# A change to a kernel

A Trainium2 kernel in Tile for eight cores. Each change is traced through the code before it is run; then its result is given, and at the end why.

## The inputs

From the reference program:

~~~python
kernel_name = 'mk_conv_seq_d2_conv_nchw256_44b6dc'
~~~

The reference program's inputs, by name, type and shape, before any split over the cores:

~~~text
x: bfloat16 [4, 256, 56, 56]
L0_conv_w_theta: bfloat16 [128, 256]
L0_conv_b_theta: bfloat16 [128]
L0_conv_w_phi: bfloat16 [128, 256]
L0_conv_b_phi: bfloat16 [128]
L0_conv_w_g: bfloat16 [128, 256]
L0_conv_b_g: bfloat16 [128]
L0_conv_w_rec: bfloat16 [256, 128]
L0_conv_b_rec: bfloat16 [256]
L0_conv_bn_gamma: bfloat16 [256]
L0_conv_bn_beta: bfloat16 [256]
L0_conv_bn_mean: bfloat16 [256]
L0_conv_bn_var: bfloat16 [256]
L1_conv_in_proj_w1: bfloat16 [1024, 256]
L1_conv_conv_w1: bfloat16 [512, 4]
L1_conv_conv_b1: bfloat16 [512]
L1_conv_x_proj_w1: bfloat16 [48, 512]
L1_conv_dt_proj_w1: bfloat16 [512, 16]
L1_conv_dt_proj_b1: bfloat16 [512]
L1_conv_A_log1: bfloat16 [512, 16]
L1_conv_D1: bfloat16 [512]
L1_conv_out_proj_w1: bfloat16 [256, 512]
L1_conv_in_proj_w2: bfloat16 [1024, 256]
L1_conv_conv_w2: bfloat16 [512, 4]
L1_conv_conv_b2: bfloat16 [512]
L1_conv_x_proj_w2: bfloat16 [48, 512]
L1_conv_dt_proj_w2: bfloat16 [512, 16]
L1_conv_dt_proj_b2: bfloat16 [512]
L1_conv_A_log2: bfloat16 [512, 16]
L1_conv_D2: bfloat16 [512]
L1_conv_out_proj_w2: bfloat16 [256, 512]
L1_conv_cat_conv_w: bfloat16 [256, 512]
L1_conv_cat_conv_b: bfloat16 [256]
~~~

## The kernel

This version passes the check below. Parts that the changes do not touch are left out, as marked.

~~~python
import numpy as np
import concourse.bass as bass
import concourse.tile as tile
from concourse import mybir
from concourse.kernels import custom_comms
BF = mybir.dt.bfloat16
F16 = mybir.dt.float16
F32 = mybir.dt.float32
ALU = mybir.AluOpType
AF = mybir.ActivationFunctionType
AX = mybir.AxisListType
T = 14
CH = 392
N = 3136
def input_shard_spec():
    b = ("core_a", "core_b")
    return {
        "x": (b, None, None, None),
        "L0_conv_w_rec": ("hbm", None),
        "L0_conv_b_rec": ("hbm",),
        "L0_conv_bn_gamma": ("hbm",),
        "L0_conv_bn_beta": ("hbm",),
# ... lines 23 to 43 left out
def kernel(tc, ins, outs):
# ... lines 45 to 48 left out
    def dram(name, shape):
        return nc.dram_tensor(name, list(shape), BF)
    zD = dram("zD", (128, N))
    YFP = dram("YFP", (2, 128, N))
    YG = dram("YG", (2, 2, 128, N))
    OD = dram("OD", (128, N))
    OG = dram("OG", (8, 128, N))
    UDm = [dram(f"UDm{i}", (4, 56, 7, 4, 128)) for i in range(2)]
    YDm = [dram(f"YDm{i}", (4, 56, 7, 4, 128)) for i in range(2)]
    DTP = [dram(f"DTP{k}", (4, 8, 4, 32, 4, 56)) for k in range(2)]
# ... lines 59 to 61 left out
    ):
        tab_d = nc.inline_tensor(_tables())
        tab = cst.tile([128, 128 + 7 + 119 + 119], BF, name="tab")
# ... lines 65 to 69 left out
        hA = [ph.tile([128, 2, 512], F32, name=f"hA{k}") for k in range(2)]
        P0 = ph.tile([128, 2, 512], F32, name="P0")
        P1 = ph.tile([128, 2, 512], F32, name="P1")
        hb = [hA[0][:, 0, :], hA[0][:, 1, :], hA[1][:, 0, :]]
        PS = hA[1][:, 1, :]
        ring = [P0, P1, hA[0], hA[1]]
        rn = [0]
        def work():
            rn[0] += 1
            return ring[rn[0] % 4]
        evac_n = [0]
        def evac(o, i):
            evac_n[0] += 1
            if evac_n[0] % 2:
                nc.scalar.copy(o, i)
            else:
                nc.vector.tensor_copy(o, i)
        main = tc.sbuf_pool(name="main", bufs=1)
        mw = main.__enter__()
        ones = mw.tile([1, CH], BF, name="ones392")
        nc.vector.memset(ones[:], 1.0)
        uT = cst.tile([128, 2, 59, 28], BF, name="uT")
        nc.vector.memset(uT[:, :, 0:3, :], 0.0)
        Rt = [mw.tile([128, 8, 224], BF, name=f"R{k}") for k in range(3)]
        Wb = [mw.tile([126, 14, 4, 119], BF, name=f"W{k}") for k in range(2)]
        mt = [[mw.tile([126, 2, 4, 128], BF, name=f"m{c}_{k}") for k in range(2)] for c in range(4)]
# ... lines 96 to 101 left out
        WT = [None, None]
        def weights_load(i):
            n = str(i + 1)
            L = {}
            def wl():
                return mw.tile([128, 1024], BF, name="wl", tag="wl", bufs=3)
            L["wx"] = wl()[:].rearrange("p (b f) -> p b f", b=4)
            wsrc = L1["in_proj_w" + n].rearrange("(b p) f -> p b f", p=128)
            nc.scalar.dma_start(L["wx"], wsrc[:, 0:4])
            L["wz"] = wl()[:].rearrange("p (b f) -> p b f", b=4)
            nc.scalar.dma_start(L["wz"], wsrc[:, 4:8])
            L["wo"] = wl()[:].rearrange("p (b d) -> p b d", b=2)
            nc.scalar.dma_start(L["wo"], L1["out_proj_w" + n].rearrange("(b p) d -> p b d", p=128))
            L["xp"] = mw.tile([48, 512], BF, name="xp")
            nc.scalar.dma_start(L["xp"][:], L1["x_proj_w" + n][:, :])
            L["dtw"] = mw.tile([128, 4, 16], BF, name="dtw")
            nc.scalar.dma_start(L["dtw"][:], L1["dt_proj_w" + n].rearrange("(b p) r -> p b r", p=128))
            L["sm"] = sm = mw.tile([128, 4, 7], BF, name="sm")
            nc.gpsimd.dma_start(sm[:, :, 0:4], L1["conv_w" + n].rearrange("(b p) k -> p b k", p=128))
            L["cbr"] = mw.tile([1, 512], BF, name="cbl")
            nc.gpsimd.dma_start(L["cbr"][:], L1["conv_b" + n][:].unsqueeze(0))
            nc.gpsimd.dma_start(sm[:, :, 6:7], L1["D" + n].rearrange("(b p) -> p b", p=128).unsqueeze(2))
            L["ar"] = ar = mw.tile([128, 32, 16], BF, name="ar")
            nc.gpsimd.memset(ar[:], 0.0)
            al = L1["A_log" + n].rearrange("(i r q) n -> r q i n", r=4, q=4)
            for r in range(4):
                for q in range(4):
                    p0 = 32 * r + q * 7
                    eng = nc.gpsimd
                    eng.dma_start(ar[p0:p0 + 7, :, :], al[r, q].unsqueeze(0).to_broadcast((7, 32, 16)))
            return L
        def weights_gen(i, L, tiles):
            W = {}
            WT[i] = W
            sm = L["sm"]
            W["cbr"] = mw.tile([1, 512], BF, name="cbr", tag="cbr", bufs=2)
            nc.gpsimd.tensor_scalar(W["cbr"][:], L["cbr"][:], 0.5, None, ALU.mult)
            smh = mw.tile([128, 4, 4], BF, name="smh")
            nc.gpsimd.tensor_scalar(smh[:], sm[:, :, 0:4], 0.5, None, ALU.mult)
            W["dD"] = mw.tile([128, 4, 128], BF, name="dD", tag="dD", bufs=2)
            WX = mw.tile([128, 2, 4, 512], BF, name="WX", tag="WX", bufs=1)
            WZ = mw.tile([128, 2, 512], BF, name="WZ", tag="WZ", bufs=1)
            W["X"], W["Z"] = WX, WZ
            ae = mw.tile([128, 32, 16], F32, name="ae")
            nc.scalar.activation(ae[:], L["ar"][:], AF.Exp)
            W["A"] = [None] * 4
            ve = nc.vector if i == 0 else nc.gpsimd
            def mkA(b):
                AS = mw.tile([128, 8, 119], BF, name="AS", tag="AS", bufs=5)
                ve.memset(AS[:], 0.0)
                ve.tensor_tensor(AS[:].rearrange("p d (s n) -> p d s n", n=17)[:, :, :, 0:16],
                                        ae[:, b * 8:b * 8 + 8, :].unsqueeze(2).to_broadcast((128, 8, 7, 16)),
                                        maskA.rearrange("p (s n) -> p s n", n=17)[:, :, 0:16].unsqueeze(1).to_broadcast((128, 8, 7, 16)),
                                        ALU.mult)
                W["A"][b] = AS
            W["mkA"] = mkA
            for b in range(4):
                dg = mw.tile([128, 4, 128], BF, name="dg", tag="dg", bufs=2)
                ve.tensor_tensor(dg[:], ident.unsqueeze(1).to_broadcast((128, 4, 128)),
                                        smh[:, b, :].unsqueeze(2).to_broadcast((128, 4, 128)), ALU.mult)
                for f in range(2):
                    ps = tiles()
                    nc.tensor.matmul(ps, L["wx"][:, b, f * 128:f * 128 + 128],
                                     dg[:].rearrange("p k d -> p (k d)"), start=True, stop=True)
                    evac(WX[:, f, :, b * 128:b * 128 + 128], ps.rearrange("p (k d) -> p k d", k=4))
                    yield
            for f in range(2):
                ps = tiles()
                for b in range(4):
                    nc.tensor.matmul(ps[:, b * 128:b * 128 + 128], L["wz"][:, b, f * 128:f * 128 + 128], ident, start=True, stop=True)
                nc.scalar.mul(WZ[:, f, :], ps, 0.5)
                yield
            ps = tiles()
            for b in range(4):
                nc.tensor.matmul(ps[:, b * 48:b * 48 + 48], L["xp"][:, b * 128:b * 128 + 128], tab[0:48, 0:48], start=True, stop=True)
            XP = mw.tile([128, 4, 48], BF, name="XP", tag="XP", bufs=1)
            evac(XP[:], ps[:, 0:192].rearrange("p (b c) -> p b c", b=4))
            yield
            ps = tiles()
            for b in range(4):
                nc.tensor.matmul(ps[0:16, b * 128:b * 128 + 128], L["dtw"][:, b, :], ident, start=True, stop=True)
            XC = mw.tile([128, 4, 119], BF, name="XC", tag="XC", bufs=1)
            nc.gpsimd.memset(XC[:], 0.0)
            for b in range(4):
                nc.gpsimd.tensor_copy(XC[:, b, :].rearrange("p (s n) -> p s n", n=17)[:, :, 0:16],
                                      XP[:, b, 32:48].unsqueeze(1).to_broadcast((128, 7, 16)))
            DT = mw.tile([17, 512], BF, name="DTW", tag="DTW", bufs=2)
            evac(DT[0:16, :], ps[0:16, :])
            nc.gpsimd.dma_start(DT[16:17, :], L1["dt_proj_b" + str(i + 1)][:].unsqueeze(0))
            W["P"], W["C"], W["DT"] = XP, XC, DT
            yield
            WO = mw.tile([128, 4, 256], BF, name="WO", tag="WO", bufs=2)
# ... lines 194 to 204 left out
        def weights(i):
            for _ in weights_gen(i, WL0, lambda: work()[:, 0, :]):
                pass
            for b in range(4):
                WT[i]["mkA"](b)
            return WT[i]
        WL0 = weights_load(0)
        with tc.sbuf_pool(name="l0", bufs=1) as l0:
            xin = ins["x"].rearrange("b c h w -> (b c) (h w)")
            xk = xin.rearrange("(k p) n -> p k n", p=128)
            xb = l0.tile([128, 2, N], BF, name="xb")
# ... lines 216 to 221 left out
            xo = l0.tile([128, N], BF, name="xo")
            nc.scalar.dma_start(xo[:], xin[bass.ds((pid % 2) * 128, 128), :])
            wpg = l0.tile([128, 2, 256], BF, name="wpg")
            nc.scalar.dma_start(wpg[:, 0, :], L0["w_phi"][:, :])
            nc.scalar.dma_start(wpg[:, 1, :], L0["w_g"][:, :])
            wth = l0.tile([128, 256], BF, name="wth")
            nc.scalar.dma_start(wth[:], L0["w_theta"][:, :])
            wrec = l0.tile([128, 128], BF, name="wrec")
            nc.scalar.dma_start(wrec[:], L0["w_rec"][:, :])
            bpg = l0.tile([1, 256], BF, name="bpg")
            nc.scalar.dma_start(bpg[:, 0:128], L0["b_phi"][:].unsqueeze(0))
            nc.scalar.dma_start(bpg[:, 128:256], L0["b_g"][:].unsqueeze(0))
            vec = l0.tile([128, 6], BF, name="vec")
            for k, nm in enumerate(("bn_var", "bn_gamma", "bn_beta", "bn_mean", "b_rec", "b_theta")):
                nc.scalar.dma_start(vec[:, k:k + 1], L0[nm][:].unsqueeze(1))
            vf = l0.tile([128, 6], F32, name="vf")
            nc.vector.tensor_copy(vf[:], vec[:])
            sd = l0.tile([128, 4], F32, name="sd")
# ... lines 240 to 242 left out
            inv = l0.tile([128, 1], F32, name="inv")
# ... lines 244 to 250 left out
            wpgT = l0.tile([128, 2, 256], BF, name="wpgT")
            nc.vector.tensor_copy(wpgT[:], ps[:, 0, :].rearrange("p (k c) -> p k c", k=2))
            wrecT = l0.tile([128, 128], BF, name="wrecT")
            nc.vector.tensor_copy(wrecT[:], ps[:, 1, 0:128])
            pg = l0.tile([112, 28, 256], BF, name="pg")
# ... lines 256 to 268 left out
            sT = l0.tile([128, 128], BF, name="sT")
# ... lines 270 to 272 left out
            V = l0.tile([128, 128], BF, name="V")
# ... lines 274 to 278 left out
            PT = l0.tile([128, 2, 128], BF, name="PT")
            nc.vector.tensor_copy(PT[:], ps[:, 0, 0:256].rearrange("p (k c) -> p k c", k=2))
            qv = l0.tile([128, 4], F32, name="qv")
# ... lines 282 to 285 left out
            for c in range(4):
# ... lines 287 to 291 left out
                tmp = l0.tile([128, 2, CH], F32, name="tmp", tag="tmp", bufs=2)
                nc.scalar.activation(tmp[:], ps[:, :, 0:CH], AF.Identity, bias=qv[:, 3:4], scale=inv[:])
                zt = l0.tile([128, 2, CH], BF, name="zt", tag="zt", bufs=2)
                sl = slice(c * 2 * CH, (c + 1) * 2 * CH)
                nc.vector.tensor_tensor(zt[:], tmp[:], xo[:, sl].rearrange("p (a b) -> p a b", a=2), ALU.add)
                nc.sync.dma_start(zD[:, sl], zt[:].rearrange("p a b -> p (a b)"))
            WT[0] = weights(0)
            ztok = l0.tile([112, 14, 256], BF, name="ztok")
            nc.sync.dma_start(ztok[:], zD[:, :].flatten().rearrange("(a p f) -> p a f", p=112, f=256))
            for g0 in range(0, 14, 4):
                nb = min(4, 14 - g0)
                ps = work()
                for f in range(2):
                    for b in range(nb):
                        nc.tensor.matmul(ps[:, f, b * 112:b * 112 + 112], ztok[:, g0 + b, f * 128:f * 128 + 128],
                                         tab[0:112, 0:112], start=True, stop=True)
                for f in range(2):
                    evac(uT[:, f, 3:59, g0 * 2:(g0 + nb) * 2], ps[:, f, 0:nb * 112].rearrange("p (s t) -> p t s", t=56))
        units = [(i, c) for i in range(2) for c in range(4)]
        st = {}
        OFF = [0, 3, 7, 10]
        mn = tc.sbuf_pool(name="mn", bufs=1)
        mnp = mn
        mn = mnp.__enter__()
        dtr = mn.tile([17, CH], BF, name="dtr", tag="dtr", bufs=1)
        nc.vector.memset(dtr[:], 1.0)
        pp = [P1[:, 0, :], P1[:, 1, :]]
        pn = [0]
        def ptile():
            pn[0] += 1
            return pp[pn[0] % 2]
        def prep(u):
            i, c = units[u]
            W = WT[i]
            d = st[u] = {}
            xs = mn.tile([128, 4, CH], BF, name="xs", tag="xs", bufs=1)
            zs = mn.tile([128, 4, CH], BF, name="zs", tag="zs", bufs=1)
            XSD = dram(f"XSD{u}", (2, 128, 4, CH))
            d["XSD"] = XSD
            for hb in range(8):
                b = hb % 4
                ps = ptile()[:, 0:CH]
                if hb < 4:
                    nc.tensor.matmul(ps, W["cbr"][:, b * 128:b * 128 + 128], ones[:], start=True, stop=False)
                    for f in range(2):
                        for tap in range(4):
                            nc.tensor.matmul(ps, W["X"][:, f, tap, b * 128:b * 128 + 128],
                                             uT[:, f, c * T + tap:c * T + tap + T, :].rearrange("p t s -> p (t s)"),
                                             start=False, stop=(f == 1 and tap == 3))
                            if tap % 2 == 1 and (f, tap) != (1, 3):
                                yield
                else:
                    for f in range(2):
                        nc.tensor.matmul(ps, W["Z"][:, f, b * 128:b * 128 + 128],
                                         uT[:, f, c * T + 3:c * T + 3 + T, :].rearrange("p t s -> p (t s)"),
                                         start=(f == 0), stop=(f == 1))
                th = mn.tile([128, CH], F32, name="th", tag="th", bufs=2)
                nc.scalar.activation(th[:], ps, AF.Tanh)
                nc.vector.scalar_tensor_tensor((xs if hb < 4 else zs)[:, b, :], th[:], 1.0, ps, ALU.add, ALU.mult)
                yield
            nc.gpsimd.dma_start(XSD[0], xs[:])
            ps = ptile()[0:16, 0:CH]
            for b in range(4):
                nc.tensor.matmul(ps, W["P"][:, b, 0:16], xs[:, b, :], start=(b == 0), stop=(b == 3))
                if b == 1:
                    yield
            nc.scalar.copy(dtr[0:16, :], ps)
            yield
            dt = mn.tile([128, 4, 7, 4, T], BF, name="dt", tag="e3", bufs=2)
            for hh in range(2):
                for k in range(2):
                    b = hh * 2 + k
                    nc.tensor.matmul(P1[:, k, 0:CH], W["DT"][:, b * 128:b * 128 + 128], dtr[:], start=True, stop=True)
                for k in range(2):
                    nc.scalar.activation(dt[:, hh * 2 + k].rearrange("p s g t -> p t (s g)"),
                                         P1[:, k, 0:CH].rearrange("p (t k) -> p t k", t=T), AF.Softplus)
                if hh == 0:
                    yield
            yield
            D = DTP[u % 2]
            for b in range(4):
                for q in range(4):
                    nc.sync.dma_start(D[b].rearrange("i r p q c -> (i r) p q c")[:, q * 7:q * 7 + 7, q, :],
                                        dt[q:128:4, b].rearrange("p s g t -> p s (g t)"))
            uu = mn.tile([128, 4, T, 28], BF, name="uu", tag="e3", bufs=2)
            for b in range(4):
                nc.gpsimd.tensor_tensor(uu[:, b], dt[:, b].rearrange("p s g t -> p t (s g)"),
                                        xs[:, b, :].rearrange("p (t k) -> p t k", t=T), ALU.mult)
            yield
            ps = ptile()[0:119, 0:CH]
            for b in range(4):
                nc.tensor.matmul(ps, W["C"][:, b, :], xs[:, b, :], start=(b == 0), stop=(b == 3))
                if b == 1:
                    yield
            cr = mn.tile([119, CH], BF, name="cr", tag="cr", bufs=1)
            nc.scalar.copy(cr[:], ps)
            d["cr"] = cr
            yield
            ps = ptile()
            for blk in range(4):
                for b in range(4):
                    nc.tensor.matmul(ps[0:98, blk * 32:blk * 32 + 32], xs[:, b, blk * 98:blk * 98 + 98],
                                     W["P"][:, b, 16:48], start=(b == 0), stop=(b == 3))
                if blk == 1:
                    yield
            bcf = mn.tile([98, 4, 32], F32, name="bcf", tag="bcf", bufs=1)
            nc.scalar.copy(bcf[:], ps[0:98, 0:128].rearrange("p (a b) -> p a b", a=4))
            bct = mn.tile([98, 4, 17], BF, name="bct", tag="bct", bufs=1)
            prod = mn.tile([98, 4, 16], F32, name="prod", tag="prod", bufs=1)
            cbs = mn.tile([98, 4, 1], F32, name="cbs", tag="cbs", bufs=1)
            nc.gpsimd.tensor_copy(bct[:, :, 0:16], bcf[:, :, 0:16])
            nc.gpsimd.tensor_tensor(prod[:], bcf[:, :, 0:16], bcf[:, :, 16:32], ALU.mult)
            nc.vector.tensor_reduce(cbs[:], prod[:], AX.X, ALU.add)
            nc.gpsimd.tensor_copy(bct[:, :, 16:17], cbs[:])
            BCD = dram(f"BCD{u}", (CH, 17))
            nc.gpsimd.dma_start(BCD.rearrange("(b p) n -> p b n", p=98), bct[:])
            d["BCD"] = BCD
            yield
            ut = mn.tile([98, 4, 512], BF, name="ut", tag="tk", bufs=1)
            uf = uu[:].rearrange("p b t k -> p b (t k)")
            for blk in range(4):
                ps = ptile()
                for b in range(4):
                    nc.tensor.matmul(ps[0:98, b * 128:b * 128 + 128], uf[:, b, blk * 98:blk * 98 + 98], ident, start=True, stop=True)
                evac2(ut[:, blk, :], ps[0:98])
                yield
            for k in range(4):
                nc.gpsimd.dma_start(UDm[i][k].rearrange("t s g e -> (t s g) e")[c * CH:(c + 1) * CH].rearrange("(b p) e -> p b e", p=98),
                                    ut[:, :, k * 128:k * 128 + 128])
            nc.gpsimd.dma_start(XSD[1], zs[:])
        def evac2(o, i):
            nc.scalar.copy(o, i)
        def wbuild(u):
            d = st[u]
            Wt = Wb[u % 2]
            o = Wt[0:119].rearrange("p t g (s n) -> p t g s n", n=17)
            crv = d["cr"][:].rearrange("p (t s g) -> p t g s", s=7, g=4)
            for g in range(4):
                nc.gpsimd.tensor_tensor(o[:, :, g, :, 16], crv[:, :, g, :],
                                        maskC[0:119].unsqueeze(1).to_broadcast((119, T, 7)), ALU.mult)
            src = d["BCD"].rearrange("(t s g) n -> s t g n", s=7, g=4)
            for s in range(7):
                nc.gpsimd.dma_start(Wt[119 + s:120 + s, :, :, s * 17:s * 17 + 17], src[s:s + 1])
        def rload(u, b):
            R = Rt[(u * 4 + b) % 3]
            st[u]["R", b] = R
            nc.gpsimd.dma_start(R[:], DTP[u % 2][b].rearrange("i r p q c -> (r p) i (q c)"))
        jn = [0]
        JOBS = []
# ... lines 441 to 443 left out
        def job(u, b, J):
            i, c = units[u]
            d = st[u]
            AS = WT[i]["A"][b]
            if J == 0:
                d["a", b] = mn.tile([119, 8, 4, 224], F16, name="a", tag="a", bufs=5)
            a = d["a", b]
            R = d["R", b]
            jp, r0, nr = JOBS[J]
            ps = [P0[:, 0, :], P0[:, 1, :]] if nr == 2 else [PS]
            for sl in range(2):
                for rh in range(nr):
                    r = r0 + rh
                    il = jp * 2 + sl
                    nc.tensor.matmul(ps[rh][0:119, sl * 224:sl * 224 + 224].rearrange("p (g q t) -> p q g t", g=4, q=4),
                                     AS[32 * r:32 * r + 28, il, :],
                                     R[32 * r:32 * r + 28, il, :].rearrange("p (q g t) -> p q g t", q=4, g=4),
                                     start=True, stop=True)
            src = P0[0:119, :, 0:448] if nr == 2 else PS[0:119, 0:448].unsqueeze(1)
            nc.scalar.activation(a[:, jp * 2:jp * 2 + 2, r0:r0 + nr, :].rearrange("p s r x -> p r s x"),
                                 src.rearrange("p r (s x) -> p r s x", s=2), AF.Exp)
        def mtile(i, c, p):
            return mt[c][(p + i) % 2]
        def uin(i, c, p):
            g0, g1 = max(2 * p - 1, 0), min(2 * p + 1, 56)
            s0 = g0 - (2 * p - 1)
            m = mtile(i, c, p)
            nc.sync.dma_start(m[119:126, s0:s0 + g1 - g0].rearrange("p t g e -> p t (g e)"),
                              UDm[i][c, g0:g1].rearrange("t s g e -> s t (g e)"))
        def yout(i, c, p):
            m = mtile(i, c, p)
            nc.sync.dma_start(YDm[i][c, 2 * p - 2:2 * p].rearrange("t s g e -> s t (g e)"),
                              m[16:119:17].rearrange("p t g e -> p t (g e)"))
        def dve(c, k, n):
            i, gt = k // 56, k % 56
            if k and gt == 0:
                m2 = mtile(i - 1, c, 28)[:, 1]
                nc.vector.tensor_copy(m2[0:119], hb[n % 3][0:119, :].rearrange("p (g e) -> p g e", g=4))
                yout(i - 1, c, 28)
            if k == 112:
                return
            p, sl = (gt + 1) // 2, (gt + 1) % 2
            m = mtile(i, c, p)[:, sl]
            if gt == 0:
                nc.gpsimd.memset(m[0:119], 0.0)
                uin(i, c, 0)
                uin(i, c, 1)
                return
            a = st[k // T]["a", c]
            av = a[:].rearrange("p i r (g q t) -> p g (i r) q t", g=4, q=4)[:, :, :, :, k % T]
            nc.vector.tensor_tensor(m[0:119].rearrange("p g (J d) -> p g J d", d=4),
                                    hb[n % 3][0:119, :].rearrange("p (g J d) -> p g J d", g=4, d=4), av, ALU.mult)
            if sl == 1:
                yout(i, c, p)
            elif gt < 55:
                uin(i, c, p + 1)
        def mm(c, k, n):
            i, gt = k // 56, k % 56
            p, sl = (gt + 1) // 2, (gt + 1) % 2
            m = mtile(i, c, p)[:, sl]
            for g in range(4):
                nc.tensor.matmul(hb[n % 3][0:119, g * 128:g * 128 + 128], Wb[(k // T) % 2][:, k % T, g, :], m[:, g, :],
                                 start=True, stop=True)
        items = []
        for K in range(8 * T + 1 + OFF[3]):
            for c in range(4):
                if 0 <= K - OFF[c] <= 8 * T:
                    items.append((c, K - OFF[c]))
        pos = {}
        seq = []
        for c, k in items:
            if k > 0:
                pos[c, k] = len(seq)
                seq.append((c, k))
        done = {}
        mmp = [0]
        def flush(n):
            while mmp[0] < len(seq):
                p = mmp[0]
                c, k = seq[p]
                if p > n + 3 or (c, k - 1) not in done:
                    return
                mm(c, k - 1, p)
                mmp[0] += 1
        def step(c, k):
            n = pos.get((c, k), -1)
            dve(c, k, n)
            done[c, k] = True
            nn[0] = max(nn[0], n)
            flush(nn[0])
        nn = [-1]
        def post(u):
            i, c = units[u]
            d = st[u]
            W = WT[i]
            yt = mn.tile([98, 4, 512], BF, name="yt", tag="tk", bufs=1)
            for k in range(4):
                nc.gpsimd.dma_start(yt[:, :, k * 128:k * 128 + 128],
                                    YDm[i][k].rearrange("t s g e -> (t s g) e")[c * CH:(c + 1) * CH].rearrange("(b p) e -> p b e", p=98))
            rl = [mn.tile([128, 4, CH], BF, name="rl", tag="rl", bufs=2) for _ in range(2)]
            for k in range(2):
                nc.gpsimd.dma_start(rl[k][:], d["XSD"][k])
            yg = mn.tile([128, 4, CH], BF, name="yg", tag="e3", bufs=2)
            yield
            yield
            yield
            for b in range(4):
                ps = ptile()[:, 0:CH]
                nc.tensor.matmul(ps, W["dD"][:, b, :], rl[0][:, b, :], start=True, stop=False)
                for blk in range(4):
                    nc.tensor.matmul(ps[:, blk * 98:blk * 98 + 98], yt[:, blk, b * 128:b * 128 + 128],
                                     tab[0:98, 0:98], start=False, stop=(blk == 3))
                nc.vector.tensor_tensor(yg[:, b, :], ps, rl[1][:, b, :], ALU.mult)
                yield
            yo = mn.tile([112, 4, 256], BF, name="yo", tag="yo", bufs=1)
            for hh in range(2):
                ps = ptile()
                for k in range(2):
                    blk = hh * 2 + k
                    n = 56 if blk == 3 else 112
                    for b in range(4):
                        nc.tensor.matmul(ps[0:n, k * 256:k * 256 + 256], yg[:, b, blk * 112:blk * 112 + n], W["O"][:, b, :],
                                         start=(b == 0), stop=(b == 3))
                    yield
                for k in range(2):
                    blk = hh * 2 + k
                    n = 56 if blk == 3 else 112
                    nc.scalar.copy(yo[0:n, blk, :], ps[0:n, k * 256:k * 256 + 256])
            dst = YFP[i].flatten().rearrange("(s t f) -> t s f", t=56, f=256)
            for blk in range(4):
                n = 2 if blk == 3 else 4
                nc.gpsimd.dma_start(dst[c * T + blk * 4:c * T + blk * 4 + n], yo[0:n * 28, blk, :])
        class Stream:
            def __init__(self):
                self.q = []
                self.acc = 0.0
            def add(self, g, rate):
                self.q.append((g, rate))
            def pull(self):
                if not self.q:
                    self.acc = 0.0
                    return
                self.acc += self.q[0][1]
                while self.q and self.acc >= 1:
                    self.acc -= 1
                    try:
                        next(self.q[0][0])
                    except StopIteration:
                        self.q.pop(0)
            def drain(self):
                for g, _ in self.q:
                    for _ in g:
                        pass
                self.q = []
        def call(*fs):
            for f, *a in fs:
                f(*a)
            yield
        def wstream():
            L = weights_load(1)
            for _ in range(6):
                yield
            for _ in weights_gen(1, L, ptile):
                yield
        S = Stream()
        S.add(prep(0), 1)
        S.drain()
        wbuild(0)
        for b in range(3):
            rload(0, b)
        for J in range(10):
            job(0, 0, J)
        jobs = {}
        def addjobs(u, b, s0, s1):
            for J in range(10):
                jobs.setdefault(s0 + J * (s1 - s0) // 10, []).append((u, b, J))
        for u in range(8):
            z = u * 56
            addjobs(u, 1, z, z + 12)
            addjobs(u, 2, z + 12, z + 28)
            addjobs(u, 3, z + 28, z + 40)
            if u < 7:
                addjobs(u + 1, 0, z + 40, z + 56)
        ET = mybir.EngineType
        man = tc.manual_schedule(engines={ET.Activation})
        man.__enter__()
        for K in range(8 * T + 1 + OFF[3]):
            u, rel = K // T, K % T
            for c in range(4):
                slot = K * 4 + c
                if c == 0 and u < 8:
                    if rel == 0 and u + 1 < 8:
                        S.add(prep(u + 1), 1.2)
                    if rel == 1:
                        rload(u, 3)
                    if u + 1 < 8:
                        if rel == 7:
                            S.drain()
                            rload(u + 1, 0)
                            if u >= 2:
                                S.add(post(u - 2), 0.7)
                            if u == 2:
                                S.add(wstream(), 1.0)
                        if rel == 9:
                            rload(u + 1, 1)
                        if rel == 12:
                            rload(u + 1, 2)
                    elif rel == 0:
                        S.add(post(5), 0.7)
                if c == 0 and u < 7 and rel == 11:
                    wbuild(u + 1)
                if K == 8 * T and c == 0:
                    S.drain()
                    S.add(post(6), 0.7)
                k = K - OFF[c]
                if 0 <= k <= 8 * T:
                    step(c, k)
                for jb in jobs.get(slot, []):
                    if jb[0] == 4 and jb[2] == 0:
                        WT[1]["mkA"](jb[1])
                    job(*jb)
                S.pull()
                if c == 3 and u == 2 and rel == 13:
                    S.drain()
        S.drain()
        S.add(post(7), 1)
        S.drain()
        man.__exit__(None, None, None)
        mnp.__exit__(None, None, None)
        main.__exit__(None, None, None)
        pairs = [[0, 1], [2, 3], [4, 5], [6, 7]]
        custom_comms.collective(tc, "AllGather", ALU.bypass, pairs, [YFP[:, :, :]], [YG[:, :, :, :]])
        with tc.sbuf_pool(name="fin", bufs=1) as fin:
            cw = fin.tile([128, 512], BF, name="cw")
            nc.scalar.dma_start(cw[:], L1["cat_conv_w"][:, :])
            cbb = fin.tile([128, 1], BF, name="cbb")
            nc.scalar.dma_start(cbb[:], L1["cat_conv_b"][:].unsqueeze(1))
            cbf = fin.tile([128, 1], F32, name="cbf")
            nc.vector.tensor_copy(cbf[:], cbb[:])
            ps = work()
            for k in range(4):
                nc.tensor.matmul(ps[:, 0, k * 128:k * 128 + 128], cw[:, k * 128:k * 128 + 128], ident, start=True, stop=True)
            CT = fin.tile([128, 4, 128], BF, name="CT")
            nc.vector.tensor_copy(CT[:], ps[:, 0, :].rearrange("p (k o) -> p k o", k=4))
            zz = fin.tile([128, N], BF, name="zz")
            nc.sync.dma_start(zz[:], zD[:, :])
            ye = fin.tile([128, 2, 2, N], BF, name="ye")
            for hf in range(2):
                for i in range(2):
                    nc.sync.dma_start(ye[:, hf, i, :], YG[hf, i])
            ob = fin.tile([128, N], BF, name="ob")
            for c in range(4):
# ... lines 696 to 708 left out
~~~

## The check

Each version is built for the chip and then run in the instruction-level simulator with its race detector on. The run must end, and the outputs must be finite and agree with the reference within bounds. A version can fail by a data race, a semaphore race, a deadlock, NaN or inf, wrong values, a read of memory that it has not written, or a refusal by the build. The simulator fills memory that was never written with NaN and refuses most reads of bytes that still belong to an earlier tile. Tile gives a tile its slot at its first write; tiles of one tag take their slots in the order in which the code first writes them, while other ready work may be reordered; a deadlock over slots is found when the kernel is built.

## Change 1, to the kernel above

~~~diff
--- before.py
+++ after.py
@@ -156,7 +156,7 @@
                 W["A"][b] = AS
             W["mkA"] = mkA
             for b in range(4):
-                dg = mw.tile([128, 4, 128], BF, name="dg", tag="dg", bufs=2)
+                dg = mw.tile([128, 4, 128], BF, name="dg", tag="dg", bufs=1)
                 ve.tensor_tensor(dg[:], ident.unsqueeze(1).to_broadcast((128, 4, 128)),
                                         smh[:, b, :].unsqueeze(2).to_broadcast((128, 4, 128)), ALU.mult)
                 for f in range(2):
@@ -324,40 +324,56 @@
             i, c = units[u]
             W = WT[i]
             d = st[u] = {}
+            A, B = P1[:, 0, :], P1[:, 1, :]
             xs = mn.tile([128, 4, CH], BF, name="xs", tag="xs", bufs=1)
             zs = mn.tile([128, 4, CH], BF, name="zs", tag="zs", bufs=1)
             XSD = dram(f"XSD{u}", (2, 128, 4, CH))
             d["XSD"] = XSD
-            for hb in range(8):
-                b = hb % 4
-                ps = ptile()[:, 0:CH]
-                if hb < 4:
-                    nc.tensor.matmul(ps, W["cbr"][:, b * 128:b * 128 + 128], ones[:], start=True, stop=False)
-                    for f in range(2):
-                        for tap in range(4):
-                            nc.tensor.matmul(ps, W["X"][:, f, tap, b * 128:b * 128 + 128],
-                                             uT[:, f, c * T + tap:c * T + tap + T, :].rearrange("p t s -> p (t s)"),
-                                             start=False, stop=(f == 1 and tap == 3))
-                            if tap % 2 == 1 and (f, tap) != (1, 3):
-                                yield
-                else:
-                    for f in range(2):
-                        nc.tensor.matmul(ps, W["Z"][:, f, b * 128:b * 128 + 128],
-                                         uT[:, f, c * T + 3:c * T + 3 + T, :].rearrange("p t s -> p (t s)"),
-                                         start=(f == 0), stop=(f == 1))
+            def silu(o, ps):
                 th = mn.tile([128, CH], F32, name="th", tag="th", bufs=2)
                 nc.scalar.activation(th[:], ps, AF.Tanh)
-                nc.vector.scalar_tensor_tensor((xs if hb < 4 else zs)[:, b, :], th[:], 1.0, ps, ALU.add, ALU.mult)
-                yield
+                return lambda: nc.vector.scalar_tensor_tensor(o, th[:], 1.0, ps, ALU.add, ALU.mult)
+            def zt(b, bank):
+                ps = bank[:, 0:CH]
+                for f in range(2):
+                    nc.tensor.matmul(ps, W["Z"][:, f, b * 128:b * 128 + 128],
+                                     uT[:, f, c * T + 3:c * T + 3 + T, :].rearrange("p t s -> p (t s)"),
+                                     start=(f == 0), stop=(f == 1))
+                return silu(zs[:, b, :], ps)
+            later = None
+            for b in range(4):
+                ps = (A, B)[b % 2][:, 0:CH]
+                nc.tensor.matmul(ps, W["cbr"][:, b * 128:b * 128 + 128], ones[:], start=True, stop=False)
+                for f in range(2):
+                    for tap in range(4):
+                        nc.tensor.matmul(ps, W["X"][:, f, tap, b * 128:b * 128 + 128],
+                                         uT[:, f, c * T + tap:c * T + tap + T, :].rearrange("p t s -> p (t s)"),
+                                         start=False, stop=(f == 1 and tap == 3))
+                        if tap % 2 == 1:
+                            yield 1
+                            if later:
+                                later()
+                                later = None
+                later = silu(xs[:, b, :], ps)
+            z0 = zt(0, A)
+            yield 1
+            later()
+            yield 1
+            z0()
+            yield 0
             nc.gpsimd.dma_start(XSD[0], xs[:])
-            ps = ptile()[0:16, 0:CH]
+            ps = B[0:16, 0:CH]
             for b in range(4):
                 nc.tensor.matmul(ps, W["P"][:, b, 0:16], xs[:, b, :], start=(b == 0), stop=(b == 3))
-                if b == 1:
-                    yield
+                if b % 2:
+                    yield 1
             nc.scalar.copy(dtr[0:16, :], ps)
-            yield
+            z1 = zt(1, A)
+            yield 1
+            z1()
+            yield 0
             dt = mn.tile([128, 4, 7, 4, T], BF, name="dt", tag="e3", bufs=2)
+            hold[0] = True
             for hh in range(2):
                 for k in range(2):
                     b = hh * 2 + k
@@ -365,60 +381,79 @@
                 for k in range(2):
                     nc.scalar.activation(dt[:, hh * 2 + k].rearrange("p s g t -> p t (s g)"),
                                          P1[:, k, 0:CH].rearrange("p (t k) -> p t k", t=T), AF.Softplus)
-                if hh == 0:
-                    yield
-            yield
+                yield 1
+                yield 0
+            hold[0] = False
             D = DTP[u % 2]
-            for b in range(4):
+            uu = mn.tile([128, 4, T, 28], BF, name="uu", tag="e3", bufs=2)
+            cr = mn.tile([119, CH], BF, name="cr", tag="cr", bufs=1)
+            d["cr"] = cr
+            def dtd(b):
+                d["dtd", b] = True
                 for q in range(4):
-                    nc.sync.dma_start(D[b].rearrange("i r p q c -> (i r) p q c")[:, q * 7:q * 7 + 7, q, :],
-                                        dt[q:128:4, b].rearrange("p s g t -> p s (g t)"))
-            uu = mn.tile([128, 4, T, 28], BF, name="uu", tag="e3", bufs=2)
-            for b in range(4):
+                    (nc.sync if q % 2 else nc.gpsimd).dma_start(
+                        D[b].rearrange("i r p q c -> (i r) p q c")[:, q * 7:q * 7 + 7, q, :],
+                        dt[q:128:4, b].rearrange("p s g t -> p s (g t)"))
+            def um(b):
                 nc.gpsimd.tensor_tensor(uu[:, b], dt[:, b].rearrange("p s g t -> p t (s g)"),
                                         xs[:, b, :].rearrange("p (t k) -> p t k", t=T), ALU.mult)
-            yield
-            ps = ptile()[0:119, 0:CH]
+            ps = B[0:119, 0:CH]
+            dtd(0)
             for b in range(4):
                 nc.tensor.matmul(ps, W["C"][:, b, :], xs[:, b, :], start=(b == 0), stop=(b == 3))
-                if b == 1:
-                    yield
-            cr = mn.tile([119, CH], BF, name="cr", tag="cr", bufs=1)
+                if b % 2:
+                    yield 1
             nc.scalar.copy(cr[:], ps)
-            d["cr"] = cr
-            yield
-            ps = ptile()
+            dtd(1)
+            um(0)
+            ps = A
             for blk in range(4):
                 for b in range(4):
                     nc.tensor.matmul(ps[0:98, blk * 32:blk * 32 + 32], xs[:, b, blk * 98:blk * 98 + 98],
                                      W["P"][:, b, 16:48], start=(b == 0), stop=(b == 3))
-                if blk == 1:
-                    yield
+                if blk % 2:
+                    yield 1
+            um(1)
             bcf = mn.tile([98, 4, 32], F32, name="bcf", tag="bcf", bufs=1)
             nc.scalar.copy(bcf[:], ps[0:98, 0:128].rearrange("p (a b) -> p a b", a=4))
             bct = mn.tile([98, 4, 17], BF, name="bct", tag="bct", bufs=1)
             prod = mn.tile([98, 4, 16], F32, name="prod", tag="prod", bufs=1)
             cbs = mn.tile([98, 4, 1], F32, name="cbs", tag="cbs", bufs=1)
+            z2 = zt(2, B)
+            dtd(2)
+            um(2)
+            yield 1
+            z2()
             nc.gpsimd.tensor_copy(bct[:, :, 0:16], bcf[:, :, 0:16])
             nc.gpsimd.tensor_tensor(prod[:], bcf[:, :, 0:16], bcf[:, :, 16:32], ALU.mult)
+            z3 = zt(3, A)
+            um(3)
+            dtd(3)
+            yield 1
+            z3()
+            yield 0
             nc.vector.tensor_reduce(cbs[:], prod[:], AX.X, ALU.add)
             nc.gpsimd.tensor_copy(bct[:, :, 16:17], cbs[:])
             BCD = dram(f"BCD{u}", (CH, 17))
             nc.gpsimd.dma_start(BCD.rearrange("(b p) n -> p b n", p=98), bct[:])
             d["BCD"] = BCD
-            yield
+            yield 0
             ut = mn.tile([98, 4, 512], BF, name="ut", tag="tk", bufs=1)
             uf = uu[:].rearrange("p b t k -> p b (t k)")
             for blk in range(4):
-                ps = ptile()
+                ps = (B, A)[blk % 2]
                 for b in range(4):
                     nc.tensor.matmul(ps[0:98, b * 128:b * 128 + 128], uf[:, b, blk * 98:blk * 98 + 98], ident, start=True, stop=True)
                 evac2(ut[:, blk, :], ps[0:98])
-                yield
+                yield 1
+                if blk == 1:
+                    yield 0
             for k in range(4):
                 nc.gpsimd.dma_start(UDm[i][k].rearrange("t s g e -> (t s g) e")[c * CH:(c + 1) * CH].rearrange("(b p) e -> p b e", p=98),
                                     ut[:, :, k * 128:k * 128 + 128])
             nc.gpsimd.dma_start(XSD[1], zs[:])
+            d["UD"] = True
+        hold = [False]
         def evac2(o, i):
             nc.scalar.copy(o, i)
         def wbuild(u):
@@ -433,6 +468,8 @@
             for s in range(7):
                 nc.gpsimd.dma_start(Wt[119 + s:120 + s, :, :, s * 17:s * 17 + 17], src[s:s + 1])
         def rload(u, b):
+            while u not in st or ("dtd", b) not in st[u]:
+                S.pull()
             R = Rt[(u * 4 + b) % 3]
             st[u]["R", b] = R
             nc.gpsimd.dma_start(R[:], DTP[u % 2][b].rearrange("i r p q c -> (r p) i (q c)"))
@@ -501,9 +538,10 @@
             i, gt = k // 56, k % 56
             p, sl = (gt + 1) // 2, (gt + 1) % 2
             m = mtile(i, c, p)[:, sl]
-            for g in range(4):
+            for g in ((0, 1, 2, 3, 0) if not filler[0] else (0, 1, 2, 3, 0, 1, 2)):
                 nc.tensor.matmul(hb[n % 3][0:119, g * 128:g * 128 + 128], Wb[(k // T) % 2][:, k % T, g, :], m[:, g, :],
                                  start=True, stop=True)
+        filler = [False]
         items = []
         for K in range(8 * T + 1 + OFF[3]):
             for c in range(4):
@@ -532,11 +570,11 @@
             nn[0] = max(nn[0], n)
             flush(nn[0])
         nn = [-1]
-        def post(u):
+        def post(u, nwait=0):
             i, c = units[u]
             d = st[u]
             W = WT[i]
-            yt = mn.tile([98, 4, 512], BF, name="yt", tag="tk", bufs=1)
+            yt = mn.tile([98, 4, 512], BF, name="yt", tag="yt", bufs=1)
             for k in range(4):
                 nc.gpsimd.dma_start(yt[:, :, k * 128:k * 128 + 128],
                                     YDm[i][k].rearrange("t s g e -> (t s g) e")[c * CH:(c + 1) * CH].rearrange("(b p) e -> p b e", p=98))
@@ -544,27 +582,30 @@
             for k in range(2):
                 nc.gpsimd.dma_start(rl[k][:], d["XSD"][k])
             yg = mn.tile([128, 4, CH], BF, name="yg", tag="e3", bufs=2)
-            yield
-            yield
-            yield
-            for b in range(4):
-                ps = ptile()[:, 0:CH]
+            for _ in range(nwait):
+                yield 0
+            A, B = P1[:, 0, :], P1[:, 1, :]
+            for b in range(4):
+                ps = (B, A)[b % 2][:, 0:CH]
                 nc.tensor.matmul(ps, W["dD"][:, b, :], rl[0][:, b, :], start=True, stop=False)
                 for blk in range(4):
                     nc.tensor.matmul(ps[:, blk * 98:blk * 98 + 98], yt[:, blk, b * 128:b * 128 + 128],
                                      tab[0:98, 0:98], start=False, stop=(blk == 3))
+                yield 1
                 nc.vector.tensor_tensor(yg[:, b, :], ps, rl[1][:, b, :], ALU.mult)
-                yield
+            yield 0
             yo = mn.tile([112, 4, 256], BF, name="yo", tag="yo", bufs=1)
             for hh in range(2):
-                ps = ptile()
+                ps = (B, A)[hh]
                 for k in range(2):
                     blk = hh * 2 + k
                     n = 56 if blk == 3 else 112
                     for b in range(4):
                         nc.tensor.matmul(ps[0:n, k * 256:k * 256 + 256], yg[:, b, blk * 112:blk * 112 + n], W["O"][:, b, :],
                                          start=(b == 0), stop=(b == 3))
-                    yield
+                        if b == 1:
+                            yield 1
+                    yield 1
                 for k in range(2):
                     blk = hh * 2 + k
                     n = 56 if blk == 3 else 112
@@ -576,22 +617,17 @@
         class Stream:
             def __init__(self):
                 self.q = []
-                self.acc = 0.0
-            def add(self, g, rate):
-                self.q.append((g, rate))
+            def add(self, g, rate=None):
+                self.q.append(g)
             def pull(self):
-                if not self.q:
-                    self.acc = 0.0
-                    return
-                self.acc += self.q[0][1]
-                while self.q and self.acc >= 1:
-                    self.acc -= 1
+                while self.q:
                     try:
-                        next(self.q[0][0])
+                        return next(self.q[0])
                     except StopIteration:
                         self.q.pop(0)
+                return 0
             def drain(self):
-                for g, _ in self.q:
+                for g in self.q:
                     for _ in g:
                         pass
                 self.q = []
@@ -602,9 +638,10 @@
         def wstream():
             L = weights_load(1)
             for _ in range(6):
-                yield
+                yield 0
             for _ in weights_gen(1, L, ptile):
-                yield
+                yield 1
+                yield 0
         S = Stream()
         S.add(prep(0), 1)
         S.drain()
@@ -623,48 +660,52 @@
             addjobs(u, 2, z + 12, z + 28)
             addjobs(u, 3, z + 28, z + 40)
             if u < 7:
-                addjobs(u + 1, 0, z + 40, z + 56)
-        ET = mybir.EngineType
-        man = tc.manual_schedule(engines={ET.Activation})
+                addjobs(u + 1, 0, z + 42, z + 56)
+        man = tc.manual_schedule(engines={mybir.EngineType.PE, mybir.EngineType.Activation, mybir.EngineType.DVE})
         man.__enter__()
+        pend = []
         for K in range(8 * T + 1 + OFF[3]):
             u, rel = K // T, K % T
             for c in range(4):
                 slot = K * 4 + c
                 if c == 0 and u < 8:
-                    if rel == 0 and u + 1 < 8:
-                        S.add(prep(u + 1), 1.2)
+                    if rel == 0:
+                        if u < 7:
+                            S.add(prep(u + 1))
+                        if u >= 3:
+                            S.add(post(u - 3))
+                        if u == 2:
+                            S.add(wstream())
                     if rel == 1:
                         rload(u, 3)
-                    if u + 1 < 8:
-                        if rel == 7:
-                            S.drain()
+                    if u < 7:
+                        if rel == 9:
                             rload(u + 1, 0)
-                            if u >= 2:
-                                S.add(post(u - 2), 0.7)
-                            if u == 2:
-                                S.add(wstream(), 1.0)
-                        if rel == 9:
+                        if rel == 11:
                             rload(u + 1, 1)
-                        if rel == 12:
+                        if rel == 13:
                             rload(u + 1, 2)
-                    elif rel == 0:
-                        S.add(post(5), 0.7)
                 if c == 0 and u < 7 and rel == 11:
+                    while u + 1 not in st or "UD" not in st[u + 1]:
+                        S.pull()
+                if c == 0 and u < 7 and rel == 12:
                     wbuild(u + 1)
+                if u == 7 and rel == 6 and c == 0:
+                    S.add(post(5))
                 if K == 8 * T and c == 0:
-                    S.drain()
-                    S.add(post(6), 0.7)
+                    S.add(post(6))
                 k = K - OFF[c]
                 if 0 <= k <= 8 * T:
+                    filler[0] = not S.q
                     step(c, k)
-                for jb in jobs.get(slot, []):
-                    if jb[0] == 4 and jb[2] == 0:
-                        WT[1]["mkA"](jb[1])
-                    job(*jb)
+                pend += jobs.get(slot, [])
+                if pend and not hold[0]:
+                    for _ in range(2 if len(pend) > 1 else 1):
+                        jb = pend.pop(0)
+                        if jb[0] == 4 and jb[2] == 0:
+                            WT[1]["mkA"](jb[1])
+                        job(*jb)
                 S.pull()
-                if c == 3 and u == 2 and rel == 13:
-                    S.drain()
         S.drain()
         S.add(post(7), 1)
         S.drain()
~~~

### Trace

1. The hunks, in order.
 - `dg` goes from 2 slots to 1.
 - `prep` is rewritten. Banks `A`/`B` of `P1` are named explicitly, `th` consumers are deferred through `silu`/`zt`, and `hold` is set around Softplus. DTP stores are split over sync and gpsimd, and `d["dtd",b]` and `d["UD"]` are set.
 - `rload` pulls the stream until `dtd` is set.
 - `mm` repeats some `g` values.
 - `post` gets tag `yt` and banks B/A.
 - `Stream` has no rates. `wstream` yields more often.
 - Jobs of (u+1,0) start at z+42. The manual schedule covers PE, Activation and DVE.
 - Drains become `UD` loops, `wbuild` moves to rel 12, and jobs pass through `pend`.

2. `dg`, one slot. Each `dg` is written by `ve`, then read by two PE matmuls before the next `b` writes. The write for b+1 waits on reads already issued in code order, so no cycle arises.

3. Space. `yt` adds 4·512·2 = 4096 B and `dg` gives back 1024 B, a net +3072 B.
 - Printed `main`: `ones` 784, `Rt` 10752, `Wb` 26656, `mt` 16384, `wl` 6144, `xp` 1024, `dtw` 128, `sm` 56, `cbl` 1024, `ar` 1024, `cbr` 2048, `smh` 32, `dD` 2048, `dg` 1024, `WX` 8192, `WZ` 2048, `ae` 2048, `AS` 9520, `XP` 384, `XC` 952, `DTW` 2048, `WO` 4096. Sum 98416.
 - `mn`: `dtr` 784, `xs`+`zs` 6272, `th` 3136, `e3` 6272, `cr` 784, the small tiles 920, `tk`+`yt` 8192, `a` 71680, `rl` 6272, `yo` 2048. Sum 106360.
 - `tab` and `uT` take 7354.
 - Total 212130, about 212384 when each tile is rounded up to 32 B. The Trainium skill gives 224 − 16, about 208 KiB usable, or about 212,800. About 400 B remain; some tile lines may be left out. The printed lines fit, and this is a narrow point.

4. `th`, two slots: can a later `th` be written while an older one still awaits its read? For b=1, `later()` of b=0 runs after the first yield, before b=1's `silu`. At b=3 `th` is pending and `z0` writes another, making two live; then `later()` and `z0()` read both. `z1`, `z2` and `z3` each have their consumer before the next write. Never three live.

5. Banks in `prep`. b=0..3 use A,B,A,B; b=2's bank A is read by `later()` during b=3, before `zt(0,A)`. B is read by the last `later()` before `ps = B[0:16]`. `z1()` reads A before the Softplus matmuls use both banks. `cr` is copied from B before `zt(2,B)`, and `bcf` from A before `zt(3,A)`. `z2()` and `z3()` precede the `ut` matmuls on B and A. Each reuse follows the read in code order, and Tile orders it.

6. `post` and `weights_gen` banks. `post` uses B,A,B,A with the multiply one yield later, but only generator `q[0]` runs, so nothing else touches `P1` between. `weights_gen` evacuates before it yields.

7. Tag `e3`: `dt`, `uu`, perhaps `yg`. Generators run one after another, and each tile's last reader is inside its own generator. `zs` (one slot) is last read by `XSD[1]`, before the next `prep`. `cr` of u+1 is copied in `prep(u+1)`, traced after `wbuild(u)`. No slot waits on a later instruction.

8. `mm` repeats: `(0,1,2,3,0)` rewrites group 0 with the same operands and `start=True`. The Trainium skill says matmuls complete in program order, and `start` clears bits but not data. The other groups in the bank are complete and accumulate nothing more. Values are unchanged.

9. Does `hold` delay a job past its DVE reader? `prep` has 16 yields in the b loop, 3 around `z0`, 2 for `W["P"]`, 2 around `z1`: 23. Pull 24 sets `hold`. With a fresh stream that is slot z+23, so slots z+24..27 skip jobs.
 - Jobs (u,2) are due at 12,13,15,16,18,20,21,23,24,26. J=8 and J=9 are held, and slot z+28 pops two, exactly J=8 and J=9. The first read of `a` for c=2 is at K=14u+7, slot z+30. It fits.
 - A backlog of two pulls would hold J=9 through z+29 and break this, so the backlog must be counted.

10. Backlog. `prep` has 40 yields; pull 41 moves on to the next generator. `post` has 13.
 - u=0 and 1: fresh, empty by slot 40.
 - u=2: `prep(3)`, then `wstream` with 6 + 2·(at least 12) = 30 yields or more; 16 are taken by z+55, leaving at least 14.
 - u=3: `prep(4)` would set hold at z+37 or later, but `rload(4,0)` at z+36 pulls through pull 28, where hold is already False. At z+44 the `UD` loop finishes `prep(4)` and takes `post(0)`'s first yield; slots 44..55 take the other 12. At the next z the pull ends `post(0)` and starts `prep(5)`: backlog 0. This holds for any larger hidden yield count.
 - u=4..6: 40 + 13 pulls end by z+53. Hold is always at z+23.

11. Other job deadlines. (u,1) ends at z+10, read at z+13. (u,3) ends at z+38, read at z+43. (u+1,0) ends at z+54, read at z+56 at the earliest. The `a` slots: (2,0) is first written at slot 98, after a(0,3)'s last read at K=23, slot 95.

12. `Rt` ring of 3: `rload(u+1,0)` at z+36 replaces (u,1), finished at z+10; (u+1,1) at z+44 replaces (u,2); (u+1,2) at z+52 replaces (u,3); `rload(u,3)` at z+4 replaces (u,0), finished two slots before z. Each follows `dtd(b)` in code order.

13. Removed drains. `uin` at gt=11 reads rows 13 and 14, the latter from unit u+1. The `UD` loop runs at rel 11, c=0, before that step. `wbuild` at rel 12 has `cr` and `BCD`; it rewrites `Wb` of u−1, whose last `mm` is near rel 10, and its first reader is in the next unit.

14. `post` inputs. Unit u's last `yout` is traced at K=14(u+1)+10 at the latest. `post(5)` starts at K=104 (94 needed), `post(6)` at 112 (108 needed). Layer-1 weights: `WX`, `XP` and `XC` are rewritten by `wstream` after `prep(3)` in the queue, and `WT[1]["mkA"]` is first called at z+42, after the forced pull. `dD` and `WO` have two slots, so `post(0..3)` keep theirs.

15. Manual order on PE, Activation and DVE keeps code order, and steps 4 to 14 found every producer earlier in code than its consumer, so these queues form no cycle. The new gpsimd DMA queue carries plain SBUF to DRAM stores, which are legal.

16. Weighing: no fault was found. The riskiest access is DVE's read of `a` for c=2 at z+30, closed by the two-job pop at z+28. The SBUF total is the remaining doubt. The forecast is a pass.

Verdict before the run: it passes the check (chance of passing: 80 in 100).

### Result

The version passed the check.

## Why change 1 passed

A near version produced NaN or inf:

~~~text
concourse.bass_interp.WorkerFailure: Worker process crashed during simulation: 1 (exit code 1), 2 (exit code 1), 3 (exit code 1), 4 (exit code 1), 5 (exit code 1), 6 (exit code 1), 7 (exit code 1), 8 (exit code 1)
Worker 1 raised bass_rust.NonfiniteError: UDm1 has 3584 nan elements, 50%
(The other workers' errors are in this exception's `raised`, and on stderr.)
~~~

From that version to this one:

~~~diff
--- before.py
+++ after.py
@@ -390,4 +390,5 @@
             d["cr"] = cr
             def dtd(b):
+                d["dtd", b] = True
                 for q in range(4):
                     (nc.sync if q % 2 else nc.gpsimd).dma_start(
@@ -452,4 +453,5 @@
                                     ut[:, :, k * 128:k * 128 + 128])
             nc.gpsimd.dma_start(XSD[1], zs[:])
+            d["UD"] = True
         hold = [False]
         def evac2(o, i):
@@ -467,4 +469,6 @@
                 nc.gpsimd.dma_start(Wt[119 + s:120 + s, :, :, s * 17:s * 17 + 17], src[s:s + 1])
         def rload(u, b):
+            while u not in st or ("dtd", b) not in st[u]:
+                S.pull()
             R = Rt[(u * 4 + b) % 3]
             st[u]["R", b] = R
@@ -535,5 +539,5 @@
             p, sl = (gt + 1) // 2, (gt + 1) % 2
             m = mtile(i, c, p)[:, sl]
-            for g in ((0, 1, 2, 3) if not filler[0] else (0, 1, 2, 3, 0, 1)):
+            for g in ((0, 1, 2, 3, 0) if not filler[0] else (0, 1, 2, 3, 0, 1, 2)):
                 nc.tensor.matmul(hb[n % 3][0:119, g * 128:g * 128 + 128], Wb[(k // T) % 2][:, k % T, g, :], m[:, g, :],
                                  start=True, stop=True)
@@ -658,5 +662,5 @@
             if u < 7:
                 addjobs(u + 1, 0, z + 42, z + 56)
-        man = tc.manual_schedule()
+        man = tc.manual_schedule(engines={mybir.EngineType.PE, mybir.EngineType.Activation, mybir.EngineType.DVE})
         man.__enter__()
         pend = []
@@ -682,7 +686,8 @@
                         if rel == 13:
                             rload(u + 1, 2)
+                if c == 0 and u < 7 and rel == 11:
+                    while u + 1 not in st or "UD" not in st[u + 1]:
+                        S.pull()
                 if c == 0 and u < 7 and rel == 12:
-                    while "BCD" not in st[u + 1]:
-                        S.pull()
                     wbuild(u + 1)
                 if u == 7 and rel == 6 and c == 0:
@@ -692,5 +697,5 @@
                 k = K - OFF[c]
                 if 0 <= k <= 8 * T:
-                    filler[0] = not pend and not S.q
+                    filler[0] = not S.q
                     step(c, k)
                 pend += jobs.get(slot, [])
~~~

The riskiest place is `uin`. At gt = 11, layer 1, chain 0 (K = 67), `uin(i, c, p + 1)` reads rows 13 and 14 of `UDm[1]`. Row 14 is stored by `prep(5)`, and Tile can order the load after that store only if the code traces the store first.

The rule comes from the code: `while u + 1 not in st or "UD" not in st[u + 1]` runs at rel 11, c = 0, before `step`. `d["UD"] = True` stands after the `UDm` stores, so all of them are traced.

The near version forced `prep` only as far as `"BCD"`, at rel 12. In unit 3 the `wstream` backlog puts that forced pull, the 35th of `prep(4)`, at z+48. The other five yields take z+48 to z+52, `post(0)` gets three pulls and keeps ten yields. In unit 4 `prep(5)` therefore starts at z+10 and has 34 of its 40 yields by z+44, where row 14 is read unwritten.

The message fits. The load covers 7·2·512 = 7168 elements, of which row 14 is 3584, 50%, and the tensor named is `UDm1`. Layer 0 escapes: units 0 to 2 start `prep` with an empty queue, so `prep` ends at z+40, before z+44.

On a chip. No chip run of this version is shown, and a pass in the simulator leaves that open.

The trace in hindsight. The forecast was right. Step 13 decided it: it names rows 13 and 14 and the `UD` loop ahead of that step. Step 10 supplies the counts (40 yields in `prep`, 13 in `post`, a `wstream` backlog of at least 14), which also explain the near version's failure. The `wstream` yields in step 10 and the layer-1 weights in step 14 rested partly on left-out lines. The pass settles that the build finds room and finds no slot deadlock, and that the two-job catch-up of step 9 gives right values in the simulator.

To carry over. When paced generators replace fixed drains, count the pulls with the worst backlog. Check that each forced pull reaches the last store the next consumer reads (here the `UDm` rows, not an earlier mark such as `BCD`) and stands before that read in the code.
